# A change to a kernel

A Trainium2 kernel in Tile for eight cores. Each change is traced through the code before it is run; then its result is given, and at the end why.

## The inputs

From the reference program:

~~~python
kernel_name = 'mk_audio_tower_d1_tok_aud1d1024_r4_db41bc'
~~~

The reference program's inputs, by name, type and shape, before any split over the cores:

~~~text
x: bfloat16 [16, 2048]
L0_tok_W_h: bfloat16 [32, 1024]
L0_tok_b_h: bfloat16 [1024]
L0_tok_W_o: bfloat16 [1024, 256]
L0_tok_b_o: bfloat16 [256]
L0_tok_W_r: bfloat16 [32, 256]
L0_tok_b_r: bfloat16 [256]
L0_attn_ln_gamma: bfloat16 [256]
L0_attn_ln_beta: bfloat16 [256]
L0_attn_W_qkv: bfloat16 [256, 768]
L0_attn_b_qkv: bfloat16 [768]
L0_attn_W_proj: bfloat16 [256, 256]
L0_attn_b_proj: bfloat16 [256]
L0_ffn_clip_x: bfloat16 [1]
L0_ffn_clip_down: bfloat16 [1]
L0_ffn_w_gate: bfloat16 [704, 256]
L0_ffn_w_up: bfloat16 [704, 256]
L0_ffn_w_down: bfloat16 [256, 704]
~~~

## The kernel

This version passes the check below.

~~~python
import concourse.bass as bass
import concourse.tile as tile
from concourse import mybir
from concourse.expressions import smin
from concourse.masks import make_identity
BF = mybir.dt.bfloat16
F32 = mybir.dt.float32
I8 = mybir.dt.int8
ACT = mybir.ActivationFunctionType
ALU = mybir.AluOpType
AX = mybir.AxisListType
SHARD = ("core_a", "core_b", "hbm")
GROUP = [list(range(8))]
EPS = 1e-5
def input_shard_spec():
    return {
        "x": (SHARD, None),
        "L0_ffn_w_down": (SHARD, None),
    }
def kernel(tc, ins, outs):
    nc = tc.nc
    out = outs[0]
    x = ins["x"]
    W_h, b_h = ins["L0_tok_W_h"], ins["L0_tok_b_h"]
    W_o, b_o = ins["L0_tok_W_o"], ins["L0_tok_b_o"]
    W_r, b_r = ins["L0_tok_W_r"], ins["L0_tok_b_r"]
    gamma, beta = ins["L0_attn_ln_gamma"], ins["L0_attn_ln_beta"]
    W_qkv, b_qkv = ins["L0_attn_W_qkv"], ins["L0_attn_b_qkv"]
    W_p, b_p = ins["L0_attn_W_proj"], ins["L0_attn_b_proj"]
    clip_x, clip_d = ins["L0_ffn_clip_x"], ins["L0_ffn_clip_down"]
    w_g, w_u, w_d = ins["L0_ffn_w_gate"], ins["L0_ffn_w_up"], ins["L0_ffn_w_down"]
    with (
        tc.sbuf_pool(name="c", bufs=1) as cp,
        tc.psum_pool(name="ph", bufs=1) as php,
        tc.psum_pool(name="pp", bufs=6) as pp,
        tc.manual_schedule(),
    ):
        def sb(shape, dt, name):
            return cp.tile(shape, dt, name=name)
        def ps(shape, dt, name):
            return pp.tile(shape, dt, name=name, tag="pp")
        ident = sb([128, 128], BF, "ident")
        identf = sb([128, 128], F32, "identf")
        xt = sb([128, 2, 16], BF, "xt")
        xaug = sb([34, 256], BF, "xaug")
        wh = sb([33, 1024], BF, "wh")
        wo = sb([128, 8, 256], BF, "wo")
        wr = sb([34, 256], BF, "wr")
        rows = sb([1, 1536], BF, "rows")
        wqkv = sb([128, 2, 768], BF, "wqkv")
        wproj = sb([128, 2, 256], BF, "wproj")
        clip = sb([1, 2], BF, "clip")
        wgu = sb([128, 2, 256], BF, "wgu")
        wdn = sb([32, 704], BF, "wdn")
        ones = sb([1, 128], BF, "ones")
        epsb = sb([128, 2], F32, "epsb")
        wmine = sb([128, 704], BF, "wmine")
        wall = sb([128, 8, 704], BF, "wall")
        gm1 = sb([1, 1], F32, "gm1")
        ev1 = sb([1, 8], F32, "ev1")
        gm2 = sb([1, 1], F32, "gm2")
        ev2 = sb([1, 8], F32, "ev2")
        omine = [sb([128, 256], BF, f"omine{j}") for j in range(2)]
        oall = [sb([128, 8, 256], BF, f"oall{j}") for j in range(2)]
        mneg = [sb([128, 4, 128], BF, f"mneg{j}") for j in range(2)]
        vaug = [sb([128, 16, 17], BF, f"vaug{j}") for j in range(2)]
        wpad = sb([128, 2, 1024], BF, "wpad")
        wv = sb([128, 2, 256], BF, "wv")
        qrow = sb([1, 16, 32], BF, "qrow")
        vrow = sb([1, 256], BF, "vrow")
        ha = sb([128, 6, 256], F32, "ha")
        hm = sb([128, 6], F32, "hm")
        def row(ap):
            return ap.rearrange("(o m) -> o m", o=1)
        def dma(eng, dst, src):
            eng.dma_start(dst, src)
        SP, ACTQ, POOLQ = nc.sync, nc.scalar, nc.gpsimd
        dma(ACTQ, wh[0:32, :], W_h[:, :])
        dma(ACTQ, wo[:], W_o.rearrange("(k p) h -> p k h", p=128))
        nc.scalar.preload_act_table_set("silu_and_others")
        dma(SP, xt[:], x.rearrange("j (n l) -> n j l", l=16))
        dma(SP, wh[32:33, :], row(b_h))
        dma(SP, rows[:, 0:256], row(gamma))
        dma(SP, rows[:, 256:512], row(beta))
        dma(SP, wqkv[:], W_qkv.rearrange("(k p) c -> p k c", p=128))
        dma(SP, rows[:, 512:1280], row(b_qkv))
        dma(SP, wr[0:32, :], W_r[:, :])
        dma(SP, wr[32:33, :], row(b_r))
        dma(SP, wr[33:34, :], row(b_o))
        dma(SP, wproj[:], W_p.rearrange("(k p) c -> p k c", p=128))
        dma(SP, rows[:, 1280:1536], row(b_p))
        make_identity(nc, ident[:])
        dma(POOLQ, wdn[:], w_d[:, :])
        pid = nc.gpsimd.partition_id()
        row0 = smin(pid * 128, 576)
        dma(POOLQ, wgu[:, 0, :], w_g[bass.ds(row0, 128), :])
        dma(POOLQ, wgu[:, 1, :], w_u[bass.ds(row0, 128), :])
        dma(POOLQ, clip[:, 0:1], row(clip_x))
        dma(POOLQ, clip[:, 1:2], row(clip_d))
        nc.vector.memset(xaug[:], 1.0)
        nc.vector.memset(ones[:], 1.0)
        nc.vector.memset(wpad[:], 0.0)
        nc.vector.memset(qrow[:], 0.0)
        nc.vector.memset(epsb[:, 0:1], EPS * EPS)
        nc.vector.memset(epsb[:, 1:2], EPS)
        nc.vector.memset(hm[:], 0.0)
        nc.gpsimd.memset(ha[64:128, 5, :], 0.0)
        with tc.collective(
            replica_groups=GROUP, shared_outs=[wall[:], ev1[:], ev2[:], oall[0][:], oall[1][:]], sems=5
        ) as cc:
            one = ones[0:1, 0:1]
            JS = [slice(0, 128), slice(128, 256)]
            pxt = ps([16, 256], BF, "pxt")
            for j in range(2):
                nc.tensor.transpose(pxt[:, JS[j]], xt[:, j, :], ident[:])
            nc.vector.tensor_copy(xaug[0:16, :], pxt[:])
            hid = sb([128, 8, 256], BF, "hid")
            for a in range(4):
                ph = ps([128, 2, 256], F32, "ph")
                for b in range(2):
                    k = 2 * a + b
                    nc.tensor.matmul(ph[:, b, :], wh[:, k * 128 : k * 128 + 128], xaug[0:33, :], start=True, stop=True)
                nc.scalar.activation(hid[:, 2 * a : 2 * a + 2, :], ph[:], ACT.Silu)
            nc.scalar.preload_act_table_set("natural_log_exp_and_others")
            hps = [php.tile([128, 256], F32, name=f"hps{j}") for j in range(2)]
            def tok_out(j):
                for k in range(8):
                    nc.tensor.matmul(hps[j][:], hid[:, k, JS[j]], wo[:, k, :], start=(k == 0), stop=False)
                nc.tensor.matmul(hps[j][:], xaug[:, JS[j]], wr[:], start=False, stop=True)
            e16 = sb([128, 1], F32, "e16")
            for j in range(2):
                nc.vector.memset(mneg[j][:], 0.0)
            nc.vector.tensor_reduce(e16[:], ident[:].rearrange("p (i d) -> p i d", i=4)[:, :, 16:17], axis=AX.XY, op=ALU.max)
            nc.vector.tensor_copy(identf[:], ident[:])
            gbp = ps([128, 4], F32, "gbp")
            gbc = sb([128, 4], F32, "gbc")
            for c in range(4):
                nc.tensor.matmul(gbp[:, c : c + 1], rows[:, c * 128 : c * 128 + 128], one, start=True, stop=True)
            nc.vector.tensor_copy(gbc[:], gbp[:])
            wmx, winv, wsc = [sb([128, 1], F32, f"wmx{w}") for w in range(3)], [sb([128, 1], F32, f"winv{w}") for w in range(3)], [sb([128, 1], F32, f"wsc{w}") for w in range(3)]
            wgu8, wdn8 = sb([128, 2, 256], I8, "wgu8"), sb([32, 704], I8, "wdn8")
            wgub, wdnb = sb([128, 2, 256], BF, "wgub"), sb([32, 704], BF, "wdnb")
            nc.vector.memset(wmine[64:128, 672:704], 0.0)
            def wquant(w):
                p = 128 if w < 2 else 32
                src, q8, dst = (wgu[:, w, :], wgu8[:, w, :], wgub[:, w, :]) if w < 2 else (wdn[:], wdn8[:], wdnb[:])
                c = slice(w, w + 1)
                nc.gpsimd.tensor_scalar(q8, src, winv[w][0:p], None, ALU.mult)
                nc.gpsimd.tensor_scalar(dst, q8, wsc[w][0:p], None, ALU.mult)
            def wscale(w, p, src):
                c = slice(w, w + 1)
                nc.vector.tensor_reduce(wmx[w][0:p], src, axis=AX.X, op=ALU.max, apply_absolute_value=True)
            def wscale_inv(w, p):
                c = slice(w, w + 1)
                nc.vector.tensor_scalar(wsc[w][0:p], wmx[w][0:p], 1.0 / 127.0, None, ALU.mult)
                nc.vector.reciprocal(winv[w][0:p], wsc[w][0:p])
                wquant(w)
            wscale(2, 32, wdn[:])
            wscale_inv(2, 32)
            tok_out(0)
            nc.vector.tensor_copy(qrow[:, :, 0:16], rows[:, 512:768].rearrange("p (h d) -> p h d", d=16))
            for kh in range(2):
                nc.vector.tensor_copy(
                    wpad[:, kh, :].rearrange("p (h d) -> p h d", d=32)[:, :, 0:16],
                    wqkv[:, kh, 0:512].rearrange("p (h d) -> p h d", d=16))
            pqb = ps([128, 4], F32, "pqb")
            qbias = sb([128, 4], F32, "qbias")
            for m in range(4):
                nc.tensor.matmul(pqb[:, m : m + 1], qrow[:, 4 * m : 4 * m + 4, :].rearrange("p h d -> p (h d)"), one, start=True, stop=True)
            tok_out(1)
            def layernorm_stats(j, nm):
                st, mv = sb([128, 6], F32, f"st{nm}{j}"), sb([128, 2], F32, f"mv{nm}{j}")
                nc.vector.bn_stats(st[:], hps[j][:])
                nc.vector.bn_aggr(mv[:], st[:])
                return mv
            def rstd(j, mv, e1, e, nm):
                ln, rs = sb([128, 1], F32, f"ln{nm}{j}"), sb([128, 1], F32, f"rs{nm}{j}")
                nc.scalar.activation(ln[:], mv[:, 1:2], ACT.Ln, scale=e1, bias=epsb[:, e : e + 1])
                nc.scalar.activation(rs[:], ln[:], ACT.Exp, scale=-0.5)
                return rs
            xnT = [[sb([128, 128], BF, f"xnT{j}{kh}") for kh in range(2)] for j in range(2)]
            xn = [sb([128, 256], BF, f"xn{j}") for j in range(2)]
            qT = [sb([128, 4, 128], BF, f"qT{j}") for j in range(2)]
            kT = [sb([128, 4, 128], BF, f"kT{j}") for j in range(2)]
            def norm1(j, mv):
                rs = rstd(j, mv, 1.0 + EPS, 0, "a")
                nc.vector.tensor_scalar(xn[j][:], hps[j][:], mv[:, 0:1], rs[:], ALU.subtract, ALU.mult)
            def norm1_T(j):
                for kh in range(2):
                    pt = ps([128, 128], BF, "pt")
                    nc.tensor.transpose(pt[:], xn[j][:, kh * 128 : kh * 128 + 128], ident[:])
                    if kh == 0:
                        nc.scalar.activation(xnT[j][0][:], pt[:], ACT.Identity, scale=gbc[:, 0:1], bias=gbc[:, 2:3])
                    else:
                        nc.vector.tensor_scalar(xnT[j][1][:], pt[:], gbc[:, 1:2], gbc[:, 3:4], ALU.mult, ALU.add)
            def q_or_k(j, m0, nm):
                pq = ps([128, 4, 128], F32, nm)
                for m in range(4):
                    c = (m0 + m) * 128
                    for kh in range(2):
                        nc.tensor.matmul(pq[:, m, :], wpad[:, kh, c : c + 128], xnT[j][kh][:], start=(kh == 0), stop=(kh == 1))
                return pq
            def k_out(j, pk):
                nc.scalar.activation(kT[j][:], pk[:], ACT.Identity, bias=e16[:])
            def q_out(j, pq):
                if j == 0:
                    nc.vector.tensor_tensor(qT[j][:], pq[:], qbias[:].unsqueeze(2).broadcast_to([128, 4, 128]), ALU.add)
                else:
                    for m in range(4):
                        nc.scalar.activation(qT[j][:, m, :], pq[:, m, :], ACT.Identity, bias=qbias[:, m : m + 1])
            mv0 = layernorm_stats(0, "a")
            nc.vector.tensor_copy(qbias[:], pqb[:])
            wscale(0, 128, wgu[:, 0, :])
            norm1(0, mv0)
            wscale_inv(0, 128)
            wscale(1, 128, wgu[:, 1, :])
            norm1_T(0)
            wscale_inv(1, 128)
            mv1 = layernorm_stats(1, "a")
            norm1(1, mv1)
            k_out(0, q_or_k(0, 4, "pk"))
            pq0 = q_or_k(0, 0, "pq")
            norm1_T(1)
            q_out(0, pq0)
            ce = sb([1, 2], F32, "ce")
            csr = sb([1, 2, 128], F32, "csr")
            nc.scalar.activation(ce[:], clip[:], ACT.Exp, scale=-1.0)
            nc.vector.tensor_scalar(ce[:], ce[:], 1.0, 127.0, ALU.add, ALU.mult)
            nc.vector.reciprocal(ce[:], ce[:])
            nc.gpsimd.tensor_copy(csr[:], ce[:].unsqueeze(2).broadcast_to([1, 2, 128]))
            def scores(j, i):
                s = ps([128, 4, 128], F32, "ps")
                sl = slice(32 * i, 32 * i + 16)
                for g in range(4):
                    nc.tensor.matmul(s[:, g, :], qT[j][sl, g, :], kT[j][sl, g, :], start=True, stop=True)
                return s
            mn5 = [m[:].rearrange("p g (i d) -> p g i d", d=32) for m in mneg]
            def rowmax(j, i, s):
                nc.vector.tensor_reduce(mn5[j][:, :, i, 16:17], s[:], axis=AX.X, op=ALU.max, negate=True)
            def values(j):
                pv = ps([128, 256], F32, "pv")
                for kh in range(2):
                    nc.tensor.matmul(pv[:], xnT[j][kh][:], wqkv[:, kh, 512:768], start=(kh == 0), stop=False)
                nc.tensor.matmul(pv[:], ones[:], rows[:, 1024:1280], start=False, stop=True)
                return pv
            def values_out(j, pv):
                nc.scalar.activation(vaug[j][:, :, 0:16], pv[:].rearrange("p (h d) -> p h d", d=16), ACT.Copy)
            pT = [[sb([128, 4, 128], BF, f"pT{j}{i}") for i in range(4)] for j in range(2)]
            q2 = [sb([128, 4, 128], BF, f"q2{j}") for j in range(2)]
            ctxn = [sb([128, 256], BF, f"ctxn{j}") for j in range(2)]
            ctxT = [sb([128, 2, 128], BF, f"ctxT{j}") for j in range(2)]
            def shift(j):
                pm = ps([128, 4, 128], F32, "pm")
                nc.tensor.matmul(pm[:], ident[:], qT[j][:], start=True, stop=False)
                return pm
            def shifted_q(j, pm):
                for g in range(4):
                    nc.tensor.matmul(pm[:, g, :], mneg[j][:, g, :], ident[:], start=False, stop=(g == 3))
                if j == 0:
                    nc.scalar.activation(q2[j][:], pm[:], ACT.Copy)
                else:
                    nc.vector.tensor_copy(q2[j][:], pm[:])
            def probs(j, i):
                s = ps([128, 4, 128], F32, "pst")
                sl = slice(32 * i, 32 * i + 17)
                for g in range(4):
                    nc.tensor.matmul(s[:, g, :], kT[j][sl, g, :], q2[j][sl, g, :], start=True, stop=True)
                return s
            def probs_out(j, i, s):
                nc.scalar.activation(pT[j][i][:], s[:], ACT.Exp, scale=0.25)
            pcs = {}
            def context(j, i):
                if i == 0:
                    pcs[j] = ps([128, 16, 17], F32, "pc")
                for g in range(4):
                    h = 4 * g + i
                    nc.tensor.matmul(pcs[j][:, h, :], pT[j][i][:, g, :], vaug[j][:, h, :], start=True, stop=True)
            def normalize(j):
                den = sb([128, 16], F32, f"den{j}")
                nc.vector.tensor_scalar(den[:], pcs[j][:, :, 16], 1e-12, None, ALU.max)
                nc.vector.reciprocal(den[:], den[:])
                nc.vector.tensor_tensor(
                    ctxn[j][:].rearrange("p (h d) -> p h d", d=16), pcs[j][:, :, 0:16],
                    den[:].unsqueeze(2).broadcast_to([128, 16, 16]), ALU.mult)
            def project_T(j):
                pct = ps([128, 2, 128], BF, "pct")
                for kh in range(2):
                    nc.tensor.transpose(pct[:, kh, :], ctxn[j][:, kh * 128 : kh * 128 + 128], ident[:])
                nc.vector.tensor_copy(ctxT[j][:], pct[:])
            def project(j):
                for kh in range(2):
                    nc.tensor.matmul(hps[j][:], ctxT[j][:, kh, :], wproj[:, kh, :], start=False, stop=(kh == 1), skip_group_check=True)
            x2 = [sb([128, 256], F32, f"x2{j}") for j in range(2)]
            mx = sb([128, 2], F32, "mx")
            def norm2_apply(j, mv, rs):
                nc.vector.tensor_scalar(x2[j][:], hps[j][:], mv[:, 0:1], rs[:], ALU.subtract, ALU.mult)
            def norm2_max(j):
                nc.vector.tensor_reduce(mx[:, j : j + 1], x2[j][:], axis=AX.X, op=ALU.max, apply_absolute_value=True)
            nc.vector.memset(vaug[0][:, :, 16:17], 1.0)
            nc.vector.memset(vaug[1][:, :, 16:17], 1.0)
            s0 = [scores(0, i) for i in range(4)]
            for i in range(4):
                rowmax(0, i, s0[i])
            q_out(1, q_or_k(1, 0, "pq"))
            k_out(1, q_or_k(1, 4, "pk"))
            pm0 = shift(0)
            s1 = [scores(1, i) for i in range(4)]
            for i in range(4):
                rowmax(1, i, s1[i])
            shifted_q(0, pm0)
            pm1 = shift(1)
            pv0 = values(0)
            e0 = [probs(0, i) for i in range(4)]
            shifted_q(1, pm1)
            e1 = [probs(1, i) for i in range(4)]
            pv1 = values(1)
            probs_out(0, 0, e0[0])
            values_out(0, pv0)
            for i in range(1, 4):
                probs_out(0, i, e0[i])
            probs_out(1, 0, e1[0])
            values_out(1, pv1)
            for i in range(1, 4):
                probs_out(1, i, e1[i])
            for j in range(2):
                nc.tensor.matmul(hps[j][:], ones[:], rows[:, 1280:1536], start=False, stop=False, skip_group_check=True)
            wt = ps([128, 704], BF, "wt")
            for w in range(2):
                for kh in range(2):
                    o = (w * 2 + kh) * 128
                    nc.tensor.transpose(wt[:, o : o + 128], wgub[:, w, kh * 128 : kh * 128 + 128], ident[:])
            for t in range(6):
                m = 128 if t < 5 else 64
                nc.tensor.transpose(wt[0:m, 512 + 32 * t : 544 + 32 * t], wdnb[:, 128 * t : 128 * t + m], ident[0:32, 0:32])
            nc.vector.tensor_copy(wmine[:, 0:672], wt[:, 0:672])
            nc.vector.tensor_copy(wmine[0:64, 672:704], wt[0:64, 672:704])
            inc = cc.remote_dma_broadcast_einops(wall[:], wmine[:], remote_sem=cc.sems[0], repeat="R p f -> S p R f")
            cc.wait_inc(cc.sems[0], inc, acquire=[wall[:]])
            for i in range(4):
                context(0, i)
            normalize(0)
            project_T(0)
            for i in range(3):
                context(1, i)
            project(0)
            context(1, 3)
            normalize(1)
            mv0 = layernorm_stats(0, "f")
            rs0 = rstd(0, mv0, 1.0, 1, "f")
            project_T(1)
            norm2_apply(0, mv0, rs0)
            project(1)
            mv1 = layernorm_stats(1, "f")
            rs1 = rstd(1, mv1, 1.0, 1, "f")
            norm2_max(0)
            norm2_apply(1, mv1, rs1)
            norm2_max(1)
            nc.scalar.preload_act_table_set("silu_and_others")
            def send_max(src, gm, ev, sem, nm):
                pmx = ps([1, 128], F32, f"pmx{nm}")
                r = sb([128, 1], F32, f"r{nm}")
                nc.vector.tensor_reduce(r[:], src, axis=AX.X, op=ALU.max)
                nc.tensor.transpose(pmx[:], r[:], identf[:])
                nc.vector.tensor_reduce(gm[:], pmx[:], axis=AX.X, op=ALU.max)
                inc = cc.remote_dma_broadcast_einops(ev[:], gm[:], remote_sem=sem, repeat="R p f -> S p (R f)")
                cc.wait_inc(sem, inc, acquire=[ev[:]])
            def get_scale(ev, c, nm):
                pg = ps([128, 8], F32, f"pg{nm}")
                nc.tensor.matmul(pg[:], csr[:, c, :], ev[:], start=True, stop=True)
                g = sb([128, 2], F32, f"g{nm}")
                nc.vector.tensor_reduce(g[:, 0:1], pg[:], axis=AX.X, op=ALU.max)
                nc.vector.reciprocal(g[:, 1:2], g[:, 0:1])
                return g[:, 0:1], g[:, 1:2]
            px2 = ps([128, 2, 256], F32, "px2")
            x2T = sb([128, 2, 256], F32, "x2T")
            send_max(mx[:], gm1, ev1, cc.sems[1], "1")
            for j in range(2):
                for kh in range(2):
                    nc.tensor.transpose(px2[:, kh, JS[j]], x2[j][:, kh * 128 : kh * 128 + 128], identf[:])
            nc.scalar.activation(x2T[:], px2[:], ACT.Copy)
            sx, inv = get_scale(ev1, 0, "1")
            x8 = [sb([128, 256], I8, f"x8{kh}") for kh in range(2)]
            xq = [sb([128, 256], BF, f"xq{kh}") for kh in range(2)]
            for kh in range(2):
                nc.vector.tensor_scalar(x8[kh][:], x2T[:, kh, :], inv, None, ALU.mult)
            nc.scalar.activation(xq[0][:], x8[0][:], ACT.Copy)
            nc.vector.tensor_copy(xq[1][:], x8[1][:])
            sg = sb([128, 6, 256], F32, "sg")
            for t in range(6):
                m = 128 if t < 5 else 64
                pgu = ps([128, 2, 256], F32, "pgu")
                for w in range(2):
                    for kh in range(2):
                        o = (w * 2 + kh) * 128 + 128 - m
                        nc.tensor.matmul(pgu[0:m, w, :], wall[:, t, o : o + m], xq[kh][:], start=(kh == 0), stop=(kh == 1))
                nc.scalar.activation(sg[0:m, t, :], pgu[0:m, 0, :], ACT.Silu, scale=sx[0:m])
                nc.vector.scalar_tensor_tensor(ha[0:m, t, :], pgu[0:m, 1, :], sx[0:m], sg[0:m, t, :], ALU.mult, ALU.mult)
                nc.vector.tensor_reduce(hm[0:m, t : t + 1], ha[0:m, t, :], axis=AX.X, op=ALU.max, apply_absolute_value=True)
            send_max(hm[:], gm2, ev2, cc.sems[2], "2")
            sh, inv2 = get_scale(ev2, 1, "2")
            h8 = sb([128, 6, 256], I8, "h8")
            hq = sb([128, 6, 256], BF, "hq")
            nc.scalar.activation(h8[:, 4:6, :], ha[:, 4:6, :], ACT.Copy, scale=inv2)
            nc.scalar.activation(hq[:, 4:6, :], h8[:, 4:6, :], ACT.Copy, scale=sh)
            for a in range(2):
                nc.vector.tensor_scalar(h8[:, 2 * a : 2 * a + 2, :], ha[:, 2 * a : 2 * a + 2, :], inv2, None, ALU.mult)
                nc.vector.tensor_scalar(hq[:, 2 * a : 2 * a + 2, :], h8[:, 2 * a : 2 * a + 2, :], sh, None, ALU.mult)
            out_r = out.rearrange("(r j) n d -> j n r d", j=2)
            incs = []
            for j in range(2):
                for n, t in enumerate((0, 1, 4, 5, 2, 3)):
                    m = 128 if t < 5 else 64
                    nc.tensor.matmul(hps[j][:].rearrange("p (r c) -> p r c", r=8), hq[0:m, t, JS[j]], wall[0:m, :, 512 + 32 * t : 544 + 32 * t], start=False, stop=(n == 5), skip_group_check=True)
                if j == 0:
                    nc.scalar.activation(omine[j][:], hps[j][:], ACT.Copy)
                else:
                    nc.vector.tensor_copy(omine[j][:], hps[j][:])
                inc = cc.remote_dma_broadcast_einops(oall[j][:], omine[j][:], remote_sem=cc.sems[3 + j], repeat="R p f -> S p R f")
                incs.append(inc)
            for j in range(2):
                cc.wait_inc(cc.sems[3 + j], incs[j], acquire=[oall[j][:]])
                (nc.sync if j == 0 else nc.scalar).dma_start(out_r[j], oall[j][:])
~~~

## The check

Each version is built for the chip and then run in the instruction-level simulator with its race detector on. The run must end, and the outputs must be finite and agree with the reference within bounds. A version can fail by a data race, a semaphore race, a deadlock, NaN or inf, wrong values, a read of memory that it has not written, or a refusal by the build. The simulator fills memory that was never written with NaN and refuses most reads of bytes that still belong to an earlier tile. Tile gives a tile its slot at its first write; tiles of one tag take their slots in the order in which the code first writes them, while other ready work may be reordered; a deadlock over slots is found when the kernel is built.

## Change 1, to the kernel above

~~~diff
--- before.py
+++ after.py
@@ -2,6 +2,7 @@
 import concourse.tile as tile
 from concourse import mybir
 from concourse.expressions import smin
+from concourse.libnrt import PhysicalAddress, get_dma_mask_from_physical, logical_to_physical_core_id
 from concourse.masks import make_identity
 BF = mybir.dt.bfloat16
 F32 = mybir.dt.float32
@@ -406,7 +407,18 @@
                 nc.vector.tensor_scalar(h8[:, 2 * a : 2 * a + 2, :], ha[:, 2 * a : 2 * a + 2, :], inv2, None, ALU.mult)
                 nc.vector.tensor_scalar(hq[:, 2 * a : 2 * a + 2, :], h8[:, 2 * a : 2 * a + 2, :], sh, None, ALU.mult)
             out_r = out.rearrange("(r j) n d -> j n r d", j=2)
-            incs = []
+            def route(arm, rank):
+                src, dst = (logical_to_physical_core_id(arm.logical - arm.logical % 8 + r) for r in (rank, 0))
+                return PhysicalAddress.from_phys(dst), get_dma_mask_from_physical(src, dst)
+            def to_rank0(j):
+                for arm in tc.SwitchCoreId([mybir.EngineType.Pool], n=128):
+                    rank = arm.logical % 8
+                    if rank:
+                        pa, mask = route(arm, rank)
+                        cc.remote_dma(oall[j][:, rank, :], omine[j][:], remote_sem=cc.sems[3 + j], pid=pa.pnc, routing_id=pa.rid, dma_engine_mask=mask)
+                    else:
+                        total = sum(route(arm, r)[1].bit_count() for r in range(1, 8))
+                        cc.wait_inc(cc.sems[3 + j], total, acquire=[oall[j][:]])
             for j in range(2):
                 for n, t in enumerate((0, 1, 4, 5, 2, 3)):
                     m = 128 if t < 5 else 64
@@ -415,8 +427,6 @@
                     nc.scalar.activation(omine[j][:], hps[j][:], ACT.Copy)
                 else:
                     nc.vector.tensor_copy(omine[j][:], hps[j][:])
-                inc = cc.remote_dma_broadcast_einops(oall[j][:], omine[j][:], remote_sem=cc.sems[3 + j], repeat="R p f -> S p R f")
-                incs.append(inc)
-            for j in range(2):
-                cc.wait_inc(cc.sems[3 + j], incs[j], acquire=[oall[j][:]])
-                (nc.sync if j == 0 else nc.scalar).dma_start(out_r[j], oall[j][:])
+                to_rank0(j)
+                nc.scalar.dma_start(out_r[j][:, 0, :], omine[j][:])
+                nc.sync.dma_start(out_r[j][:, 1:8, :], oall[j][:, 1:8, :])
~~~

### Trace

1. The diff, hunk by hunk.
 - Hunk 1 imports `PhysicalAddress`, `get_dma_mask_from_physical` and `logical_to_physical_core_id`. It touches no buffer.
 - Hunk 2 removes `incs = []` and adds `route` and `to_rank0`. It touches `oall[j][:, rank, :]`, `omine[j]` and `cc.sems[3]`, `cc.sems[4]`, on the Pool engine, inside `tc.SwitchCoreId`.
 - Hunk 3 removes the broadcast of `omine[j]`, the loop with its two `cc.wait_inc` calls, and the whole-tile store of `oall[j]`. It adds `to_rank0(j)`, a store of `omine[j]` to `out_r[j][:, 0, :]` on the scalar queue, and a store of `oall[j][:, 1:8, :]` to `out_r[j][:, 1:8, :]` on the sync queue.
 - No tile, PSUM tag or semaphore count is added.

2. Names and scope. `route` and `to_rank0` use `tc`, `cc`, `mybir`, `oall` and `omine`, all bound earlier. `bit_count` is called on the mask that `get_dma_mask_from_physical` returns, which must be a Python integer. The definitions of the three imported functions and of `cc.remote_dma` are left out, so their exact argument rules cannot be traced. The names themselves resolve if the import does.

3. Shapes. `omine[j]` is `[128, 256]` BF and `oall[j]` is `[128, 8, 256]` BF. `oall[j][:, rank, :]` is `[128, 256]`, with partitions in dim 0 and 256 contiguous elements, 512 bytes per partition. Rank 1 writes bytes 512 to 1023 of each partition's row, rank 4 writes 2048 to 2559, and rank 7 writes 3584 to 4095. The slots are disjoint.
 `out_r[j]` is `j n r d`, indexed to `[128, 8, 256]`. The store of `[:, 0, :]` takes `[128, 256]` and the store of `[:, 1:8, :]` takes `[128, 7, 256]` on both sides. The shapes agree, and the two output ranges do not overlap.

4. Engine legality. `omine` and `oall` come from `cp`, an SBUF pool, so the DMAs touch no PSUM. `hps[j]` is still evacuated by ScalarE for j=0 and by VectorE for j=1. Pool issues a remote DMA with SBUF operands and no PSUM operand. No dtype changes, so no cast is asked of an HWDGE queue.

5. Semaphores on rank 0. Could the wait on `cc.sems[3]` pass early? The sender's arm passes `dma_engine_mask=mask`, where the mask is `route(arm, rank)[1]`. Rank 0 sums `route(arm, r)[1].bit_count()` for r = 1 to 7, from the same function with the same source and destination.
 Each participating engine's last descriptor adds one to the semaphore, as the Trainium skill states under DMA: Bandwidth & Descriptors. If the remote call counts the same way, seven senders sum to `total` exactly. Seven DMAs share one semaphore, which that page warns about for intermediate waits, but here the only wait is for the full sum. A full sum leaves no sender outstanding. Batch j=1 uses `cc.sems[4]`, so j=0 and j=1 cannot fill each other's count. Whether `remote_dma` adds exactly one per mask bit is in a line left out.

6. Deadlock. Rank 0's Pool blocks in the j=0 arm until seven ranks send. Do those ranks depend on rank 0's Pool afterwards? Their last dependence is `send_max(hm[:], gm2, ev2, cc.sems[2], "2")`, which rank 0 issues before `get_scale(ev2, 1, "2")`, and so before its own `hq` and `omine[0]`. The j=1 matmuls and the copy into `omine[1]` use TensorE and VectorE on every rank, not Pool. No cycle appears.

7. Order of the store on rank 0. `nc.sync.dma_start(out_r[j][:, 1:8, :], oall[j][:, 1:8, :])` reads bytes that the arm's `acquire=[oall[j][:]]` marks. The dependency is Pool to SP, and the semaphores for it are generated from the tile's access history. Slot 0 of `oall` is not read, which matches the absence of a self-send: `omine[0]` on rank 0 goes straight to `out_r[0][:, 0, :]`. Rank 0's output is therefore complete: index 0 from itself, 1 to 7 from the others.

8. The other ranks. Take rank 3, j=0. The arm runs `if rank:`, so it sends `omine[0]` to rank 0's `oall[0][:, 3, :]`. `dst` is always built from `r = 0`, so no core ever addresses rank 3's `oall`. There is also no wait in this arm.
 Who writes rank 3's `oall[0][:, 1:8, :]`? The removed `remote_dma_broadcast_einops(oall[j][:], omine[j][:], ...)` was the only writer on every core, and its `wait_inc` went with it. No `memset` names `oall`. Listing it in `shared_outs` declares it but is not a printed write.

9. What rank 3 then does. The two added stores stand outside `for arm in tc.SwitchCoreId`, so all eight cores execute them. Rank 3's sync queue reads `oall[0][:, 1:8, :]`, which is 128 × 7 × 512 bytes that no one has written and the simulator has filled with NaN. Ranks 1, 2 and 4 to 7 do the same, and j=1 repeats it. The store puts those bytes into that core's `out`.

10. A second consequence on the same ranks. Rank 3's `nc.scalar.dma_start(out_r[j][:, 0, :], omine[j][:])` places its own batch at r=0, where the reference has rank 0's batch. That is finite but misplaced. Only rank 0's copy of `out` is right.

11. Could this be excused? If only rank 0's `out` were compared, and the NaN copy on seven cores were tolerated, the version would be right. No printed line gates the stores or names rank 0 as the only judged core. The stated rule counts a read of unwritten memory as a failure. The deliberate naming of `to_rank0` suggests its author relied on rank 0 alone, which leaves real doubt.

12. Weighing. Rank 0's path closes on shapes, counts and ordering, apart from the unseen body of `remote_dma`. On ranks 1 to 7 the unwritten read of `oall[j][:, 1:8, :]` is certain on every schedule, and j=0 is met first. NaN in those cores' outputs and the misplaced slot 0 follow from the same two stores. The forecast is a failure by a read of memory never written, with NaN in the outputs as the nearest alternative report and a pass possible only if rank 0 alone is judged.

Verdict before the run: it reads memory that it has not written, or goes out of bounds (chance of passing: 36 in 100).

### Result

The version read memory that it had not written, or went out of bounds.

~~~text
concourse.bass_interp.WorkerFailure: Worker process crashed during simulation: 2 (exit code 1), 3 (exit code 1), 4 (exit code 1), 5 (exit code 1), 6 (exit code 1), 7 (exit code 1), 8 (exit code 1)
Worker 2 raised RuntimeError: Attempt to read data for sbuf tensor oall0_128 (id: 29) accessed memory that's uninitialized
(The other workers' errors are in this exception's `raised`, and on stderr.)
~~~

## Trying a fix

Steps 8 and 9 found this fault. The workers count from 1, so workers 2 to 8 are ranks 1 to 7, and `oall0_128` is `oall[0]`. The repair confines the store of slots 1 to 7 to rank 0, the only core that receives them.

~~~diff
--- before.py
+++ after.py
@@ -420,4 +420,5 @@
                         total = sum(route(arm, r)[1].bit_count() for r in range(1, 8))
                         cc.wait_inc(cc.sems[3 + j], total, acquire=[oall[j][:]])
+                        nc.gpsimd.dma_start(out_r[j][:, 1:8, :], oall[j][:, 1:8, :])
             for j in range(2):
                 for n, t in enumerate((0, 1, 4, 5, 2, 3)):
@@ -430,3 +431,2 @@
                 to_rank0(j)
                 nc.scalar.dma_start(out_r[j][:, 0, :], omine[j][:])
-                nc.sync.dma_start(out_r[j][:, 1:8, :], oall[j][:, 1:8, :])
~~~

Ranks 1 to 7 no longer read `oall`, and rank 0 reads it in its own arm after the count over seven senders. Pool issues the store because the switch names only Pool. No peer needs rank 0's Pool after its second maximum is sent. The risks are a local DMA inside an arm, and a check that also judges the outputs of ranks 1 to 7, which now stay mostly unwritten. Chance of passing: 73 in 100.

The patched version passed the check.

The run confirms that gating the store of slots 1 to 7 to rank 0 removes the unwritten read; the patched version was not run on a chip. The patch cures the fault and keeps the send to one core. That store moves from the sync queue to Pool, a choice no run tested alone. On ranks 1 to 7 the scalar stores still put their own batches at r = 0 of `out_r`, and r = 1 to 7 stay unwritten, which the check accepts.

## Why change 1 failed

The check's rule decides the case: most reads of memory that the version has not written fail, a store's read of an SBUF tile among them, whether or not the bytes read matter to the judged result. Before the change `remote_dma_broadcast_einops` filled `oall[j]` on every core, so a store on every core was sound. On a chip (not run) the code gives the same picture: the seven cores would store stale bytes into their own `out`, and rank 0's result would be untouched.

The trace in hindsight. Steps 8 and 9 hold and decide the case. Step 6 is false at "Rank 0's Pool blocks in the j=0 arm": by default `cc.wait_inc` executes nothing and holds no engine; rank 0's later accesses to `oall[j]`, in the failing version the sync store, wait for the count. Step 7's "The dependency is Pool to SP" is false for the same reason: the store waits on the announced semaphore count. On ranks 1 to 7 the join after the arms pads the count, so there the store is not held back although no data arrives. Step 6's absence of a cycle stands, and it still does in the patched version, where Pool itself issues rank 0's store and waits for the seven senders. Step 5 rested on the unprinted body of `remote_dma`.

The first result settles step 11's second condition: the read is not tolerated. The workers crashed at it, so the NaN that steps 9 and 12 put into those cores' outputs never got there. The pass supports step 11's first condition: the outputs of ranks 1 to 7 are evidently not judged, since step 10's misplaced slot 0 remains in the patched version and does not fail the check.

To carry over. When an all-core broadcast becomes a send to one core, list every read of the receive buffer that still runs on all cores, and find who writes those bytes on a core that receives nothing.
